# A change to a kernel

A Trainium2 kernel in raw Bass. Each change is traced through the code before it is run; then its result is given, and at the end why.

## The inputs

The reference program's inputs, by name, type and shape:

~~~text
x: float32 [16, 128, 128]
cond_1024: float32 [16, 128]
L0_cond_Wx: float32 [128, 512]
L0_cond_Wh: float32 [128, 512]
L0_cond_b: float32 [512]
L0_attn_Wq: float32 [128, 16, 64]
L0_attn_Wkv_down: float32 [128, 32]
L0_attn_Wk_up: float32 [32, 16, 64]
L0_attn_Wv_up: float32 [32, 16, 64]
L0_attn_Wout: float32 [16, 64, 128]
L0_cond2_Wz: float32 [256, 128]
L0_cond2_bz: float32 [128]
L0_cond2_Wr: float32 [256, 128]
L0_cond2_br: float32 [128]
L0_cond2_Wh: float32 [256, 128]
L0_cond2_bh: float32 [128]
L0_cond2_Wp: float32 [128, 128]
L0_cond2_bp: float32 [128]
L0_ffn_gate_w: float32 [8, 128]
L0_ffn_w1: float32 [8, 128, 512]
L0_ffn_b1: float32 [8, 512]
L0_ffn_w2: float32 [8, 512, 128]
L0_ffn_b2: float32 [8, 128]
~~~

## The kernel

This version passes the check below. Parts that the changes do not touch are left out, as marked.

~~~python
import numpy as np
import concourse.bass as bass
from concourse import mybir
from contextlib import ExitStack
B, T, D = 16, 128, 128
H, HD, LD = 16, 64, 32
E, F = 8, 512
# ... lines 8 to 92 stand in the diff
    bf16 = mybir.dt.bfloat16
    ALU = mybir.AluOpType
    ACT = mybir.ActivationFunctionType
    AX = mybir.AxisListType
    ctx = ExitStack()
    with ctx:
        def sb(name, shape, dt=f32):
            return ctx.enter_context(nc.sbuf_tensor(name, shape, dt))
# ... lines 101 to 104 left out
        ident = sb("ident", [128, 128])
        ident16 = sb("ident16", [128, 128], bf16)
# ... lines 107 to 110 left out
        cmask = sb("cmask", [128, 4, TB], bf16)
        bias = sb("bias", [128, 2, 128])
        biasP = sb("biasP", [128, 2, 128], bf16)
        b1 = sb("b1", [128, E, FC])
# ... lines 115 to 117 left out
        still = sb("still", [128, 512], bf16)
# ... lines 119 to 127 left out
        Wvo = sb("Wvo", [128, HG, D])
# ... lines 129 to 138 left out
        w1hi = sb("w1hi", [128, E, F], f16)
        w1lo = sb("w1lo", [128, E, F], f16)
        w2 = sb("w2", [128, E, FC, D])
        xT = sb("xT", [128, T * B])
        x1T = sb("x1T", [128, T * B])
# ... lines 144 to 162 left out
        latlo = sb("latlo", [128, B, T], f16)
        latNhi = sb("latNhi", [128, B, LD + 1], f16)
# ... lines 165 to 177 stand in the diff
        Wout = early[:, 2048:4096].rearrange("p (h d) -> p h d", h=H)
        WkT = early[:, 4096:4608].rearrange("p (h c) -> p h c", h=H)
        WvT = early[:, 4608:5120].rearrange("p (h c) -> p h c", h=H)
# ... lines 181 to 186 left out
        gt = sb("gt", [128, 2, E, E])
        rank = sb("rank", [128, 2, E])
        den = sb("den", [128, 2, E])
# ... lines 190 to 196 stand in the diff
        pS = pb("pS", [128, 512])
        pV = pb("pV", [128, 512])
        pC = pb("pC", [128, 512])
        pH = [pb(f"pH{n}", [128, 512]) for n in range(2)]
        pY = pb("pY", [128, 512])
# ... lines 202 to 255 left out
        lat_done = sem("lat_done")
        lat_split = sem("lat_split")
        latn_done = sem("latn_done")
        q_mm = sem("q_mm")
        q_hi = sem("q_hi")
        q_lo = sem("q_lo")
        qbd_done = sem("qbd_done")
        s_mm = sem("s_mm")
        mx_done = sem("mx_done")
        exp_done = sem("exp_done")
        pt_mm = sem("pt_mm")
        pt_done = sem("pt_done")
        pt_split = sem("pt_split")
        o_mm = sem("o_mm")
        rs_done = sem("rs_done")
        on_done = sem("on_done")
        ot_done = sem("ot_done")
        proj_mm = sem("proj_mm")
        x1_done = sem("x1_done")
# ... lines 275 to 281 left out
        route = [sem(f"route{n}") for n in range(2)]
        up_mm = sem("up_mm")
        gelu = sem("gelu")
        down_mm = sem("down_mm")
        acc_done = sem("acc_done")
        stored = [sem(f"stored{n}") for n in range(6)]
        block = ctx.enter_context(nc.Block())
        def whole(t):
            return t[tuple(slice(None) for _ in t.shape)]
        GATE = (slice(0, 3), slice(3, 4))
# ... lines 292 to 302 stand in the diff
            return TB * (p + 1)
        @block.sync
        def _(sp):
# ... lines 306 to 323 left out
            for i in range(NG):
                m, tg = visit_of(i)
                sp.wait_ge(acc_done, ORDER[(m, E - 1, tg)] + 1)
                row = (2 + i) * TOK
# ... lines 328 to 334 stand in the diff
        def _(pool):
            pool.memset(whole(bias), 0.0).then_inc(cleared, 1)
# ... lines 337 to 355 left out
            def split_latents(G):
                c = slice(GS * G, GS * G + GS)
                pool.wait_ge(lat_done, G + 1)
                pool.tensor_copy(lathi[:, :, c], latT[:, :, c]).then_inc(lat_split, 1)
                pool.wait_ge(lat_split, 2 * G + 1)
                pool.tensor_tensor(latlo[:, :, c], latT[:, :, c], lathi[:, :, c], ALU.subtract).then_inc(lat_split, 1)
                pool.wait_ge(lat_split, 2 * G + 2)
# ... lines 363 to 369 stand in the diff
                    pool.wait_ge(s_mm, n - 1)
# ... lines 371 to 377 stand in the diff
                pool.wait_ge(r_cmp, 2 * n + 1)
                pool.tensor_tensor(e, e, tri[:, :, :], ALU.mult).then_inc(r_rank, 1)
# ... lines 380 to 394 left out
        def _(pe):
            def mm(o, lhsT, rhs, start=False, stop=True):
                return nc.tensor.matmul(o, lhsT=lhsT, rhs=rhs, start=start, stop=stop, skip_group_check=True)
            def flat(t):
# ... lines 399 to 415 stand in the diff
                mm(pL[:, :, :, :].rearrange("p g s b -> p (g s b)"), biasP[:, 0, :], ind[:, :], start=True)
                if G == 0:
                    pe.wait_ge(set_lwx, 2)
                    pe.wait_ge(loaded_x0, 16)
                if G == 1:
                    pe.wait_ge(loaded_x, 16)
                for g in range(4):
                    mm(pL[:, g, :, :].rearrange("p s b -> p (s b)"), lWx[:, g, :], xT[:, G * TOK:(G + 1) * TOK])
# ... lines 424 to 435 left out
            def lat_q(G, k):
                hi, lo = (flat(t[:, GS * G + 1:GS * G + GS + 1, :]) for t in (hhi, hlo))
                pe.wait_ge(l_lo, GS * G + GS)
                if G == 0:
                    pe.wait_ge(set_kvd, 2)
# ... lines 441 to 492 stand in the diff
                if routed:
                    pe.wait_ge(r_copy, 2 * routed)
            def values(n, k):
                p, u = divmod(n, NU)
                pe.wait_ge(pt_split, n + 1)
# ... lines 498 to 521 stand in the diff
                    pe.wait_ge(set_gru, 8)
# ... lines 523 to 529 stand in the diff
            def g_step(t):
                s = t % GS
                if t % 4 == 0:
                    pe.wait_ge(g_p, t // 4 + 1)
                    for g in range(2):
                        last = mm(pG[:, g, s, :], gW1[:, g, :], gp)
# ... lines 536 to 544 left out
            def g_candidate(t):
                pe.wait_ge(g_rh, t + 1)
                W = gW1 if t % 4 == 0 else gW2
                mm(pG[:, 2, t % GS, :], W[:, 2, :], gRZ[:, 0, :]).then_inc(g_cand, 1)
            def g_propagate(t):
                pe.wait_ge(g_h, t + 1)
                mm(pG[:, 3, (t + 1) % GS, :], gWp[:, :], g8[:, t, :]).then_inc(g_prop, 1)
# ... lines 552 to 600 stand in the diff
                        last = mm(Y, hid[:, e % NHID, c, TOK * tg:TOK * (tg + 1)], w2[:, e, c, :])
                    last.then_inc(down_mm, 1)
# ... lines 603 to 609 left out
            for k in range(STEPS):
                t, g = k, k - LAG
                prop = 0 <= g < T - 1 and g % 4 == 3
# ... lines 613 to 626 stand in the diff
                if 0 <= g < T:
# ... lines 628 to 657 stand in the diff
                        last = mm(pH[0][:, LD * h:LD * (h + 1)], WqT[:, h, :], WkT[:, h, :], start=(h % 8 == 0))
                    last.then_inc(fold_qk, 1)
                if k in (4, 5):
                    for h in range(8 * (k - 4), 8 * (k - 3)):
                        q, hg = h % HQ, h // HQ
                        last = mm(pH[1][32 * q:32 * q + 32, D * hg:D * (hg + 1)], WvT[:, h, :], Wout[:, h, :], start=True)
                    last.then_inc(fold_vo, 1)
# ... lines 665 to 671 stand in the diff
        def _(act):
            A = nc.scalar.activation
            act.dma_start(whole(h0T), a["h0T"]).then_inc(loaded_h, 16)
            act.dma_start(xT[:, 0:TOK], a["xT"][:, 0:TOK]).then_inc(loaded_x0, 16)
# ... lines 676 to 689 left out
            def setup(k):
# ... lines 691 to 721 left out
                if k in (14, 15):
                    c = slice(512 * (k - 14), 512 * (k - 13))
                    act.wait_ge(set_b2lo, k - 11)
                    A(b2P[96:128, c], b2[96:128, c], ACT.Copy).then_inc(set_b2, 1)
                if k in W1_STEP:
# ... lines 727 to 741 stand in the diff
                act.wait_ge(mx_done, n + 1)
                if n == 0:
                    act.wait_ge(cleared, NCLEAR)
# ... lines 745 to 778 stand in the diff
                if t < T:
# ... lines 780 to 790 stand in the diff
                if t < T:
# ... lines 792 to 805 stand in the diff
        def _(dve):
            V = nc.vector
            V.memset(whole(still), 0.0).then_inc(set_still, 1)
# ... lines 809 to 831 left out
            def setup(k):
# ... lines 833 to 856 left out
                if k == 6:
                    V.tensor_copy(cmask[:, :, :], mask32[:, :].unsqueeze(1).to_broadcast([128, 4, TB])).then_inc(set_mask, 1)
            def lat_copy(G):
                dve.wait_ge(lat_mm, G + 1)
                if G == 0:
# ... lines 862 to 892 stand in the diff
                V.reciprocal(rs[:, :].unsqueeze(2), V_[:, :, LD:LD + 1]).then_inc(rs_done, 1)
            def normalise(n):
                dve.wait_ge(rs_done, n + 1)
# ... lines 896 to 913 stand in the diff
                h = n % 2
                dve.wait_ge(r_mm, n + 1)
                V.tensor_copy(lg[:, h, :], pV[:, 256:256 + E]).then_inc(r_copy, 1)
# ... lines 917 to 919 left out
            def route_first(n):
                h, at = n % 2, 10 * (n // 2)
                dve.wait_ge(r_copy, 2 * n + 1)
                V.tensor_reduce(lmax[:, h, :], lg[:, h, :], AX.X, ALU.max).then_inc(route[h], 1)
                li, lj = lg[:, h, :].unsqueeze(2).to_broadcast([128, E, E]), lg[:, h, :].unsqueeze(1).to_broadcast([128, E, E])
                V.tensor_tensor(eq[:, h, :, :], lj, li, ALU.is_equal).then_inc(r_cmp, 1)
                V.tensor_tensor(gt[:, h, :, :], lj, li, ALU.is_gt).then_inc(r_cmp, 1)
                dve.wait_ge(route[h], at + 1)
                V.tensor_scalar(low[:, h, :], lg[:, h, :], lmax[:, h, 0:1], None, ALU.subtract).then_inc(r_low, 1)
            def route_soft(n):
                h, at = n % 2, 10 * (n // 2)
                dve.wait_ge(r_th, n + 1)
                V.tensor_scalar(den[:, h, :], th[:, h, :], -1.0, 1.0, ALU.mult, ALU.add).then_inc(route[h], 1)
                dve.wait_ge(route[h], at + 2)
                V.reciprocal(den[:, h, :], den[:, h, :]).then_inc(route[h], 1)
                dve.wait_ge(route[h], at + 3)
                V.scalar_tensor_tensor(ex[:, h, :], th[:, h, :], 1.0, den[:, h, :], ALU.add, ALU.mult).then_inc(route[h], 1)
            def route_pick(n):
                h, at = n % 2, 10 * (n // 2)
                dve.wait_ge(route[h], at + 4)
                V.tensor_reduce(sums[:, h, 0:1], ex[:, h, :], AX.X, ALU.add).then_inc(route[h], 1)
                dve.wait_ge(r_rank, 2 * n + 2)
                V.tensor_reduce(rank[:, h, :], gt[:, h, :, :], AX.X, ALU.add).then_inc(r_ranked, 1)
                dve.wait_ge(r_ranked, n + 1)
                V.scalar_tensor_tensor(picked[:, h, :], rank[:, h, :], 2.0, ex[:, h, :], ALU.is_lt, ALU.mult).then_inc(route[h], 1)
                dve.wait_ge(route[h], at + 6)
                V.tensor_reduce(sums[:, h, 1:2], picked[:, h, :], AX.X, ALU.add).then_inc(route[h], 1)
            def route_gates(n):
                m, tg = visit_of(n)
                h, at = n % 2, 10 * (n // 2)
                dve.wait_ge(route[h], at + 7)
                V.scalar_tensor_tensor(sums[:, h, 2:3], sums[:, h, 0:1], 1.0e-9, sums[:, h, 1:2], ALU.mult, ALU.add).then_inc(route[h], 1)
# ... lines 952 to 983 stand in the diff
                if 0 <= g < T:
                    at = T if g % 4 == 0 else g - 1
                    prev, last = g8[:, at, :], T + 1
                    dve.wait_ge(g_tanh, g + 1)
# ... lines 988 to 999 stand in the diff
                    dve.wait_ge(g_b, g + 1)
                    keep = -SH / 2 if g % 4 == 0 else -0.5
                    V.scalar_tensor_tensor(ghi[:, g, :], gA[:, :], keep, gB[:, :], ALU.mult, ALU.add).then_inc(g_hi, 1)
# ... lines 1003 to 1011 left out
                if t < T:
                    dve.wait_ge(l_mul, t + 1)
# ... lines 1014 to 1023 stand in the diff
                    V.tensor_tensor(hfull[:, :], oK[:, :], lC[:, :], ALU.mult).then_inc(l_h, 1)
                    dve.wait_ge(l_h, t + 1)
                    V.tensor_tensor(hlo[:, t + 1, :], hfull[:, :], hhi[:, t + 1, :], ALU.subtract).then_inc(l_lo, 1)
# ... lines 1027 to 1043 stand in the diff
    x = {k: np.asarray(v) for k, v in inputs.items()}
# ... lines 1045 to 1047 left out
    cols = np.arange(4 * TOK) // TOK
# ... lines 1049 to 1086 left out
~~~

## The check

Each version is built for the chip and then run in the instruction-level simulator with its race detector on. The run must end, and the outputs must be finite and agree with the reference within bounds. A version can fail by a data race, a semaphore race, a deadlock, NaN or inf, wrong values, a read of memory that it has not written, or a refusal by the build. The simulator fills memory that was never written with NaN and refuses most reads of bytes that still belong to an earlier tile. The race detector takes semaphore waits and drains, with what follows from them, as order. Queue order serves between TensorE's matmuls and transposes, except in the row-tile case below; on another engine it does not order a compute instruction's write after an earlier compute instruction's read, whatever the distance. It also counts as data races, when nothing orders them, two engines on one PSUM bank and 32-partition quadrant, reads included; two matmuls from different row tiles of one tiling mode into one bank and quadrant; and two Pool instructions in which different Q7 cores both read or both write the same 16 partitions, the cores being counted from each operand's start partition. A wait on an engine's compute instruction covers its earlier compute instructions. Most reads of SBUF or PSUM bytes last written under another tensor's name are refused, padding included.

## Change 1, to the kernel above

~~~diff
--- before.py
+++ after.py
@@ -8,85 +8,96 @@
 GS = 8
 TOK = GS * B
 NG = T // GS
-TB = 16
+TB = 8
 NBLK = T // TB
 HQ = 4
 HG = H // HQ
-NU = B // 2
+NU = B // 4
 FC = F // 128
 NEG = -1.0e30
 SH = 256.0
 SW = 256.0
 SP = SH * SW
 W1_STEP = (17, 18, 19, 20, 21, 22, 23, 25)
-LAG = 30
+LAG = 18
 LAST = T + LAG
-O_S, O_T, O_V = 2, 4, 5
-O_P = (10, 13)
-NVIS = NBLK + 1
-WARM_END = 42
+O_S, O_T, O_V, O_P = 2, 4, 5, 9
+WARM_END = 30
 FOLDS = (2, 3, 4, 5)
 NHID = 8
-UPS = tuple(42 + e for e in range(E))
-DOWNS = ((46, "A", (0, 0)), (47, "A", (1, 0)), (48, "B", (2, 0)), (49, "A", (3, 0)), (50, "A", (4, 0)), (50, "B", (0, 1)),
-         (51, "A", (1, 1)), (51, "B", (2, 1)), (52, "A", (3, 1)), (52, "B", (4, 1)), (53, "B", (5, 0)), (54, "B", (5, 1)),
-         (55, "B", (6, 0)), (57, "B", (6, 1)), (59, "B", (7, 0)), (60, "B", (7, 1)))
+STEPS = LAST + 8
+TILES = [[0]] + [[2 * m - 1, 2 * m] for m in range(1, 7)] + [[13], [14], [15]]
+NVIS = len(TILES)
+UPS_ONE = (0, 0, 1, 1, 2, 2, 3, 3)
+UPS_TWO = (30, 31, 32, 33, 38, 39, 40, 41)
+FIRST_UP = {0: 30, 7: LAST - 8, 8: LAST - 4, 9: LAST}
+DOWNS_TWO = ((34, "A", 0, 0), (34, "B", 0, 1), (35, "A", 1, 0), (35, "B", 1, 1), (36, "A", 2, 0), (36, "B", 2, 1),
+             (37, "B", 3, 0), (38, "B", 3, 1), (42, "A", 4, 0), (42, "B", 4, 1), (43, "A", 5, 0), (43, "B", 5, 1),
+             (44, "A", 6, 0), (44, "B", 6, 1), (45, "B", 7, 0), (46, "B", 7, 1))
+DOWNS_FIRST = ((34, "A"), (34, "B"), (35, "A"), (35, "B"), (36, "A"), (36, "B"), (37, "B"), (38, "B"))
 def unit_at(k, o):
     q, u = divmod(k - o, TB)
     return NU * (q - 1) + u if u < NU and 1 <= q <= NBLK else None
-def half_at(k):
-    for h, o in enumerate(O_P):
-        q, r = divmod(k - o, TB)
-        if r == 0 and 1 <= q <= NBLK:
-            return 2 * (q - 1) + h
-    return None
+def period_at(k):
+    q, r = divmod(k - O_P, TB)
+    return q - 1 if r == 0 and 1 <= q <= NBLK else None
 def latents_at(k):
     return k // GS - 1 if k % GS == 0 and GS <= k <= T else None
 def visit_of(i):
-    return (i + 1) // 2, 0 if i == 0 else (i - 1) % 2
-def tiles_of(m):
-    return [i for i in (2 * m - 1, 2 * m) if 0 <= i < NG]
-def route_step(i):
-    m, tg = visit_of(i)
-    return LAST if i == NG - 1 else TB * m + (30 if i < 2 * m else 44 if 0 < i < NG - 2 else 38)
+    return [(m, tiles.index(i)) for m, tiles in enumerate(TILES) if i in tiles][0]
 def route_stages(i):
-    at = route_step(i)
-    return (at, at + 1, at + 2, at + 2, at + 2) if i >= NG - 2 else (at + 1, at + 2, at + 3, at + 4, at + 5)
-def up_step(m, e):
-    return LAST + e if m == NVIS - 1 else 150 + e if m == NVIS - 2 else TB * m + UPS[e]
+    at = GS * i + 26
+    if i > 12:
+        return at, at + (1 if i < NG - 1 else 0), at + 2 - (i == NG - 1), at + 3 - (i == NG - 1), at + 3
+    return at, at + 1, at + 2, at + 6, at + 8
+def up_tasks():
+    tasks = {}
+    for m, tiles in enumerate(TILES):
+        for e in range(E):
+            if len(tiles) == 1:
+                tasks.setdefault((FIRST_UP[m] + UPS_ONE[e], e % 2), []).append((m, e, (0, 1, 2, 3)))
+            else:
+                for half in range(2):
+                    tasks.setdefault((2 * TB * m + UPS_TWO[e], half), []).append((m, e, (2 * half, 2 * half + 1)))
+    return tasks
 def down_groups():
     groups = {}
-    for m in range(NVIS):
-        n = len(tiles_of(m))
-        if m == NVIS - 1:
+    for m, tiles in enumerate(TILES):
+        if len(tiles) == 2:
+            for at, slot, e, tg in DOWNS_TWO:
+                if m == 6 and e == 7:
+                    at, slot = 45, "AB"[tg]
+                groups.setdefault((2 * TB * m + at, slot), []).append((m, e, tg))
+        else:
             for e in range(E):
-                groups.setdefault((LAST + 3 + e, "A"), []).append((m, e, 0))
-        elif m == NVIS - 2:
-            for e in range(E):
-                groups.setdefault((up_step(m, e) + 3, "A"), []).extend((m, e, tg) for tg in range(n))
-        else:
-            for at, slot, (e, tg) in DOWNS:
-                if tg < n:
-                    groups.setdefault((TB * m + at, slot), []).append((m, e, tg))
+                at, slot = DOWNS_FIRST[e] if m == 0 else (FIRST_UP[m] + 4 + e // 2, "AB"[e % 2])
+                groups.setdefault((at, slot), []).append((m, e, 0))
     return groups
-ROUTES = {route_step(i): i for i in range(NG)}
-FIRST, THS, SOFT, PICK, GATES = ({route_stages(i)[n]: i for i in range(NG)} for n in range(5))
-UP_AT = {}
-for _m in range(NVIS):
-    for _e in range(E):
-        UP_AT.setdefault(up_step(_m, _e), []).append((_m, _e))
+ROUTES, FIRST, SOFT, PICK, GATES = ({route_stages(i)[n]: i for i in range(NG)} for n in range(5))
+UPS = up_tasks()
+UP_NO, GELUS = {}, {}
+for _at in sorted(UPS):
+    for _m, _e, _chunks in UPS[_at]:
+        UP_NO[(_m, _e, _at[1])] = len(UP_NO)
+        GELUS[(_m, _e, _at[1])] = (sum(len(c) for at in UPS for m, e, c in UPS[at] if at < _at)) + len(_chunks)
 DOWN_AT = down_groups()
 ORDER = {}
 for _at in sorted(DOWN_AT):
     for _d in DOWN_AT[_at]:
         ORDER[_d] = len(ORDER)
-STEP_OF = {ORDER[_d]: _at for (_at, _slot), _ds in DOWN_AT.items() for _d in _ds}
-STEPS = LAST + 3 + E
-def turned_at(k):
-    n = unit_at(k, O_T)
-    return (n, "C" if n % NU == NU - 1 else "H") if n is not None else None
+def gelus_before(k, half=None):
+    done = [GELUS[(m, e, h)] for (at, h), ups in UPS.items() if at < k and half in (None, h) for m, e, c in ups]
+    return max(done, default=0)
+def gelus_of(m, e):
+    return max(n for (vm, ve, h), n in GELUS.items() if (vm, ve) == (m, e))
+def downs_before(k, slot):
+    return max([ORDER[d] + 1 for (at, sl), ds in DOWN_AT.items() if sl == slot and at < k for d in ds], default=0)
+def count(at, upto):
+    return len([k for k in range(upto) if at(k) is not None])
+TO_GELU = [k for k, half in UPS if half == 0 and (k - 1, 0) not in UPS]
+TO_EXP = [TB + O_S] + [k + 1 for k, half in UPS if half == 0 and (k + 1, 0) not in UPS and k < T]
 def slots_used(m, tg):
-    return len([n for n in range(m) if n % 3 == m % 3 and tg < len(tiles_of(n))])
+    return len([n for n in range(m) if n % 3 == m % 3 and tg < len(TILES[n])])
 def build(nc, a, out):
     f32 = mybir.dt.float32
     f16 = mybir.dt.float16
@@ -165,13 +176,13 @@
         latNlo = sb("latNlo", [128, B, LD + 1], f16)
         qh = sb("qh", [128, 2, 2, B, HG, TB], f16)
         qbd = sb("qbd", [128, 2, 2, 4, HQ, 32], f16)
-        mx = sb("mx", [128, 4])
+        mx = sb("mx", [128, 2, 4])
         P = sb("P", [128, 2, 4, 128])
         PThi = sb("PThi", [128, 2, 4, 128], f16)
         PTlo = sb("PTlo", [128, 2, 4, 128], f16)
         rs = sb("rs", [128, 4])
         On = sb("On", [128, 4, LD])
-        OT = sb("OT", [128, 2, 4, 4, 32])
+        OT = sb("OT", [128, 2, NU, 4, 32])
         hid = sb("hid", [128, NHID, FC, 2 * TOK])
         early = hid[0:HD, :, :, :].rearrange("p s c t -> p (s c t)")
         WqT = early[:, 0:2048].rearrange("p (h d) -> p h d", h=H)
@@ -190,7 +201,7 @@
         ex = sb("ex", [128, 2, E])
         picked = sb("picked", [128, 2, E])
         sums = sb("sums", [128, 2, 4])
-        gates = sb("gates", [128, 2, 2, E])
+        gates = sb("gates", [128, 3, 2, E])
         acc = sb("acc", [128, 3, 2, D])
         pL = pb("pL", [128, 4, GS, B])
         pG = pb("pG", [128, 4, GS, B])
@@ -292,11 +303,11 @@
         HALVES = (0.5, 1.0)
         NCLEAR = 12
         PARTS = (0, 64, 96)
-        def S_of(L):
-            return pS[:, :].rearrange("p (j t) -> p j t", j=4)[:, :, 0:L]
+        def S_of(L, n):
+            return (pS if n % 2 else pH[0])[:, :].rearrange("p (j t) -> p j t", j=4)[:, :, 0:L]
         V_ = pV[:, 0:256].rearrange("p (j c) -> p j c", j=4)
-        def seq(t, p, h):
-            return t[:, :].rearrange("p (t b) -> p t b", b=B)[:, TB * p:TB * (p + 1), 8 * h:8 * h + 8].rearrange("p t b -> p b t")
+        def seq(t, p):
+            return t[:, :].rearrange("p (t b) -> p t b", b=B)[:, TB * p:TB * (p + 1), :].rearrange("p t b -> p b t")
         def bank_of(slot):
             return pV if slot == "A" else pY
         def keys(p):
@@ -328,7 +339,7 @@
                 sp.dma_start(out[row:row + TOK, :], acc[:, m % 3, tg, :]).then_inc(stored[2 * (m % 3) + tg], 16)
             for m in range(NVIS - 3, NVIS):
                 for tg in range(2):
-                    used = slots_used(m, tg) + (tg < len(tiles_of(m)))
+                    used = slots_used(m, tg) + (tg < len(TILES[m]))
                     if used:
                         sp.wait_ge(stored[2 * (m % 3) + tg], 16 * used)
         @block.gpsimd
@@ -363,7 +374,7 @@
             def spread_queries(n):
                 p, u = divmod(n, NU)
                 if u == 0:
-                    pool.wait_ge(q_lo, 4 * (2 * p + 2))
+                    pool.wait_ge(q_lo, HG * (p + 1))
                 if n == 0:
                     pool.wait_ge(cleared, NCLEAR)
                 if n >= 2:
@@ -371,7 +382,7 @@
                 for q in range(HQ):
                     r = slice(32 * q, 32 * q + 32)
                     pool.tensor_copy(qbd[r, n % 2, :, :, q, :],
-                                     qh[r, p % 2, :, 2 * u:2 * u + 2, :, :].rearrange("p l b (g c) t -> p l (b g) (c t)", g=2)).then_inc(qbd_done, 1)
+                                     qh[r, p % 2, :, 4 * u:4 * u + 4, :, :].rearrange("p l b g t -> p l b (g t)")).then_inc(qbd_done, 1)
                 pool.wait_ge(qbd_done, HQ * (n + 1))
             def rank_experts(n):
                 e, g = eq[:, n % 2, :, :], gt[:, n % 2, :, :]
@@ -399,17 +410,7 @@
                 return t.rearrange("p a b -> p (a b)")
             def keep_warm(k, n):
                 for _ in range(n):
-                    mm((pY if k < 8 else pH[0])[:, :], still[:, 0:128], still[:, :], start=True)
-            def before_c(k):
-                nq = len([j for j in range(k) if latents_at(j) is not None])
-                npj = len([j for j in range(k) if half_at(j) is not None])
-                turned = [turned_at(j)[0] for j in range(k) if turned_at(j) is not None and turned_at(j)[1] == "C"]
-                if nq:
-                    pe.wait_ge(q_lo, 4 * nq)
-                if npj:
-                    pe.wait_ge(x1_done, npj)
-                if turned:
-                    pe.wait_ge(pt_split, turned[-1] + 1)
+                    mm((pY if k < 8 else pH[1])[:, :], still[:, 0:128], still[:, :], start=True)
             def l_fill(G):
                 if G:
                     pe.wait_ge(l_tanh, GS * G)
@@ -441,52 +442,51 @@
                     pe.wait_ge(set_qk, 1)
                     pe.wait_ge(set_qklo, 1)
                 before = [ORDER[d] for (j, slot), ds in DOWN_AT.items() if slot == "B" and j < k for d in ds]
+                if downs_before(k, "B"):
+                    pe.wait_ge(acc_done, downs_before(k, "B"))
                 if G:
                     pe.wait_ge(lat_done, G)
-                if before:
-                    pe.wait_ge(acc_done, max(before) + 1)
                 M = pY[:, 3 * TOK:4 * TOK]
                 mm(M, Wkvdhi[:, :], hi, start=True)
                 mm(M, Wkvdhi[:, :], lo)
                 mm(M, Wkvdlo[:, :], hi).then_inc(lat_mm, 1)
-                before_c(k)
+                if count(lambda j: unit_at(j, O_T), k):
+                    pe.wait_ge(pt_split, count(lambda j: unit_at(j, O_T), k))
                 for g in range(HG):
                     Y, heads = pC[:, TOK * g:TOK * (g + 1)], slice(128 * g, 128 * (g + 1))
                     mm(Y, Wqkhi[:, heads], hi, start=True)
                     mm(Y, Wqkhi[:, heads], lo)
                     last = mm(Y, Wqklo[:, heads], hi)
                 last.then_inc(q_mm, 1)
-            def scores(n):
+            def scores(n, k):
                 p, u = divmod(n, NU)
-                L = keys(p)
+                L, S4 = keys(p), S_of(keys(p), n)
                 if n == 0:
                     pe.wait_ge(set_mask, 2)
-                pe.wait_ge(lat_split, 2 * (2 * p + 2))
+                pe.wait_ge(lat_split, 2 * (p + 1))
                 pe.wait_ge(qbd_done, HQ * (n + 1))
-                if n:
-                    pe.wait_ge(exp_done, 4 * n)
-                mm(S_of(L)[:, :, L - TB:L], ident16[:, :], cmask[:, :, :], start=True)
+                if n >= 2:
+                    pe.wait_ge(exp_done, 4 * (n - 1))
+                if n % 2:
+                    if count(period_at, k):
+                        pe.wait_ge(x1_done, count(period_at, k))
+                elif gelus_before(k, 0):
+                    pe.wait_ge(gelu, gelus_before(k, 0))
+                mm(S4[:, :, L - TB:L], ident16[:, :], cmask[:, :, :], start=True)
                 for j in range(4):
-                    b = 2 * u + j // 2
-                    S = S_of(L)[:, j, :]
+                    b = 4 * u + j
+                    S = S4[:, j, :]
                     mm(S, flat(qbd[:, n % 2, 0, j, :, :]), lathi[:, b, 0:L])
                     mm(S, flat(qbd[:, n % 2, 0, j, :, :]), latlo[:, b, 0:L])
                     last = mm(S, flat(qbd[:, n % 2, 1, j, :, :]), lathi[:, b, 0:L])
                 last.then_inc(s_mm, 1)
-            def turn_probs(n, k):
+            def turn_probs(n):
                 pe.wait_ge(exp_done, 4 * (n + 1))
-                if turned_at(k)[1] == "C":
-                    before_c(k)
-                    bank = pC
-                else:
-                    if n:
-                        pe.wait_ge(pt_split, n)
-                    ups = len([at for at in UP_AT if at < k])
-                    if ups:
-                        pe.wait_ge(gelu, 4 * ups)
-                    bank = pH[1]
+                pe.wait_ge(q_lo, HG * (n // NU + 1))
+                if n:
+                    pe.wait_ge(pt_split, n)
                 for j in range(4):
-                    last = nc.tensor.transpose(bank[:, 128 * j:128 * (j + 1)], P[:, n % 2, j, :], ident[:, :])
+                    last = nc.tensor.transpose(pC[:, 128 * j:128 * (j + 1)], P[:, n % 2, j, :], ident[:, :])
                 last.then_inc(pt_mm, 1)
             def copied(k):
                 routed = len([j for j in ROUTES if j < k])
@@ -498,24 +498,25 @@
                 pe.wait_ge(latn_done, 2 * (p + 1))
                 if n:
                     pe.wait_ge(on_done, n)
-                before = [ORDER[d] for (j, slot), ds in DOWN_AT.items() if slot == "A" and j < k for d in ds]
-                if before:
-                    pe.wait_ge(acc_done, max(before) + 1)
+                if downs_before(k, "A"):
+                    pe.wait_ge(acc_done, downs_before(k, "A"))
                 copied(k)
                 for j in range(4):
-                    b = 2 * u + j // 2
+                    b = 4 * u + j
                     mm(V_[:, j, 0:LD + 1], PThi[:, n % 2, j, :], latNhi[:, b, :], start=(j == 0))
                     mm(V_[:, j, 0:LD + 1], PThi[:, n % 2, j, :], latNlo[:, b, :])
                     last = mm(V_[:, j, 0:LD + 1], PTlo[:, n % 2, j, :], latNhi[:, b, :])
                 last.then_inc(o_mm, 1)
-            def project(hh, k):
-                pe.wait_ge(ot_done, 4 * (hh + 1))
-                if hh == 0:
+            def project(p):
+                pe.wait_ge(ot_done, NU * (p + 1))
+                if p == 0:
                     pe.wait_ge(set_vo, 1)
-                before_c(k)
+                else:
+                    pe.wait_ge(x1_done, p)
+                pe.wait_ge(exp_done, 4 * NU * (p + 1))
                 for g in range(HG):
-                    o = OT[:, hh % 2, :, :, :].rearrange("p u (b g) (c t) -> p u b g c t", g=2, c=2)[:, :, :, g // 2, g % 2, :]
-                    last = mm(pC[:, 0:TOK], Wvo[:, g, :], o.rearrange("p u b t -> p (u b) t"), start=(g == 0))
+                    o = OT[:, p % 2, :, :, TB * g:TB * (g + 1)].rearrange("p u j t -> p (u j) t")
+                    last = mm(pS[:, 0:TOK], Wvo[:, g, :], o, start=(g == 0))
                 last.then_inc(proj_mm, 1)
             def g_fill(G):
                 if G == 0:
@@ -523,7 +524,7 @@
                     pe.wait_ge(set_gbias, 6)
                 else:
                     pe.wait_ge(g_c, GS * G)
-                pe.wait_ge(x1_done, 2 * (G // 2) + 2)
+                pe.wait_ge(x1_done, G + 1)
                 mm(pG[:, :, :, :].rearrange("p g s b -> p (g s b)"), biasP[:, 1, :], ind[:, :], start=True)
                 for g in range(3):
                     mm(pG[:, g, :, :].rearrange("p s b -> p (s b)"), gWx[:, g, :], x1T[:, G * TOK:(G + 1) * TOK])
@@ -552,49 +553,43 @@
             def route_x(n, k):
                 pe.wait_ge(g_h, GS * (n + 1))
                 copied(k)
-                units = len([j for j in range(k + 1) if unit_at(j, O_V) is not None])
-                before = [ORDER[d] for (j, slot), ds in DOWN_AT.items() if slot == "A" and j <= k for d in ds]
-                pe.wait_ge(on_done, units)
-                if before:
-                    pe.wait_ge(acc_done, max(before) + 1)
+                pe.wait_ge(on_done, count(lambda j: unit_at(j, O_V), k + 1))
+                if downs_before(k + 1, "A"):
+                    pe.wait_ge(acc_done, downs_before(k + 1, "A"))
                 mm(pV[:, 256:256 + E], flat(g8[:, GS * n:GS * (n + 1), :]), gateW[:, :], start=True)
                 nc.tensor.transpose(pV[:, 384:512], x1T[:, n * TOK:(n + 1) * TOK], ident[:, :]).then_inc(r_mm, 1)
-            def expert_up(m, e, cp, k):
-                n = 2 * (E * m + e) + cp
-                turned = [turned_at(j)[0] for j in range(k + 1) if turned_at(j) is not None and turned_at(j)[1] == "H"]
-                if cp == 1 and turned:
-                    pe.wait_ge(pt_split, turned[-1] + 1)
-                if n == 0:
+            def expert_up(m, e, half, chunks, k):
+                if UP_NO[(m, e, half)] == 0:
                     pe.wait_ge(set_w1, E)
-                tiles = tiles_of(m)
+                tiles = TILES[m]
                 W = len(tiles) * TOK
                 pe.wait_ge(g_lo, GS * (tiles[-1] + 1))
-                if n >= 2:
-                    pe.wait_ge(gelu, 2 * (n - 1))
+                if gelus_before(k, half):
+                    pe.wait_ge(gelu, gelus_before(k, half))
+                if half == 0 and count(lambda j: unit_at(j, O_S), k):
+                    pe.wait_ge(exp_done, 4 * count(lambda j: unit_at(j, O_S), k - 1))
                 hi, lo = (flat(t[:, GS * tiles[0]:GS * (tiles[-1] + 1), :]) for t in (ghi, glo))
-                for c in range(2):
-                    Y, cols = pH[cp][:, 256 * c:256 * c + W], slice(128 * (2 * cp + c), 128 * (2 * cp + c + 1))
-                    mm(Y, w1hi[:, e, cols], hi, start=(c == 0))
+                for at, c in enumerate(chunks):
+                    Y, cols = pH[half][:, W * at:W * (at + 1)], slice(128 * c, 128 * (c + 1))
+                    mm(Y, w1hi[:, e, cols], hi, start=(at == 0))
                     mm(Y, w1hi[:, e, cols], lo)
                     last = mm(Y, w1lo[:, e, cols], hi)
                 last.then_inc(up_mm, 1)
             def experts_down(k, slot):
                 for at, (m, e, tg) in enumerate(DOWN_AT[(k, slot)]):
                     n = ORDER[(m, e, tg)]
-                    pe.wait_ge(gelu, 4 * (E * m + e + 1))
+                    pe.wait_ge(gelu, gelus_of(m, e))
                     if n == 0:
                         pe.wait_ge(set_b2, 6)
                         pe.wait_ge(set_ones, 4)
                     if at == 0:
-                        before = [ORDER[d] for (j, sl), ds in DOWN_AT.items() if sl == slot and j < k for d in ds]
-                        if before:
-                            pe.wait_ge(acc_done, max(before) + 1)
-                        units = len([j for j in range(k) if unit_at(j, O_V) is not None])
+                        if downs_before(k, slot):
+                            pe.wait_ge(acc_done, downs_before(k, slot))
                         if slot == "A":
-                            pe.wait_ge(on_done, units)
+                            pe.wait_ge(on_done, count(lambda j: unit_at(j, O_V), k))
                             copied(k)
                         else:
-                            pe.wait_ge(lat_done, len([j for j in range(k + 1) if latents_at(j) is not None]))
+                            pe.wait_ge(lat_done, count(latents_at, k + 1))
                     Y = bank_of(slot)[:, D * at:D * (at + 1)]
                     mm(Y, onesP[:, :], b2P[:, D * e:D * (e + 1)], start=(at == 0))
                     for c in range(FC):
@@ -613,14 +608,14 @@
                 if 0 <= g < T:
                     g_step(g)
                 if unit_at(k, O_T) is not None:
-                    turn_probs(unit_at(k, O_T), k)
+                    turn_probs(unit_at(k, O_T))
                 if unit_at(k, O_V) is not None:
                     values(unit_at(k, O_V), k)
                 elif LAG <= k < WARM_END:
                     keep_warm(k, 3)
-                if half_at(k) is not None and k % TB == O_P[1]:
-                    project(half_at(k), k)
-                if latents_at(k) is not None and k % TB == 0:
+                if period_at(k) is not None:
+                    project(period_at(k))
+                if latents_at(k) is not None:
                     lat_q(latents_at(k), k)
                 if (k, "A") in DOWN_AT:
                     experts_down(k, "A")
@@ -628,30 +623,23 @@
                     g_candidate(g)
                 if t < T:
                     l_step(t)
+                for m, e, chunks in UPS.get((k, 0), []):
+                    expert_up(m, e, 0, chunks, k)
                 if (g + 1) % GS == 0 and 0 <= g + 1 < T:
                     g_fill((g + 1) // GS)
-                    if prop:
-                        g_propagate(g)
-                    prop = False
-                for m, e in UP_AT.get(k, []):
-                    expert_up(m, e, 0, k)
-                if prop and k in UP_AT:
+                if prop and ((k, 0) in UPS or (g + 1) % GS == 0):
                     g_propagate(g)
                     prop = False
                 if (k, "B") in DOWN_AT:
                     experts_down(k, "B")
                 if prop:
                     g_propagate(g)
-                if latents_at(k) is not None and k % TB != 0:
-                    lat_q(latents_at(k), k)
-                if half_at(k) is not None and k % TB != O_P[1]:
-                    project(half_at(k), k)
+                if t % GS == GS - 1 and t + 1 < T:
+                    l_fill((t + 1) // GS)
+                for m, e, chunks in UPS.get((k, 1), []):
+                    expert_up(m, e, 1, chunks, k)
                 if k in ROUTES:
                     route_x(ROUTES[k], k)
-                if t % GS == GS - 1 and t + 1 < T:
-                    l_fill((t + 1) // GS)
-                for m, e in UP_AT.get(k, []):
-                    expert_up(m, e, 1, k)
                 if k in (2, 3):
                     pe.wait_ge(loaded_fold, 4 * 16)
                     for h in range(8 * (k - 2), 8 * (k - 1)):
@@ -665,7 +653,7 @@
                 if k < WARM_END:
                     keep_warm(k, 0 if k in FOLDS else 2)
                 if unit_at(k, O_S) is not None:
-                    scores(unit_at(k, O_S))
+                    scores(unit_at(k, O_S), k)
                 if k < LAG:
                     keep_warm(k, 0 if k in FOLDS else 2)
         @block.scalar
@@ -727,15 +715,14 @@
                     e = W1_STEP.index(k)
                     act.wait_ge(loaded_moe, 4 * 16)
                     A(w1hi[:, e, :], w1[:, e, :], ACT.Copy, scale=SW).then_inc(set_w1hi, 1)
-                if k == 20:
+                if k == 12:
                     act.wait_ge(loaded_h, 16)
                     A(gp, h0T[:, :], ACT.Copy).then_inc(g_p, 1)
-            def q_copy(G):
-                par, t0 = (G // 2) % 2, GS * (G % 2)
-                act.wait_ge(q_mm, G + 1)
-                if G >= 4:
-                    act.wait_ge(qbd_done, HQ * NU * (G // 2 - 1))
-                A(qh[:, par, 0, :, :, t0:t0 + GS], pC[:, :].rearrange("p (g s b) -> p b g s", g=HG, b=B),
+            def q_copy(p):
+                act.wait_ge(q_mm, p + 1)
+                if p >= 2:
+                    act.wait_ge(qbd_done, HQ * NU * (p - 1))
+                A(qh[:, p % 2, 0, :, :, :], pC[:, :].rearrange("p (g s b) -> p b g s", g=HG, b=B),
                   ACT.Copy, scale=1.0 / SP).then_inc(q_hi, 1)
             def exps(n):
                 L = keys(n // NU)
@@ -745,34 +732,33 @@
                 if n >= 2:
                     act.wait_ge(pt_mm, n - 1)
                 for j in range(4):
-                    A(P[:, n % 2, j, 0:L], S_of(L)[:, j, :], ACT.Exp, bias=mx[:, j:j + 1]).then_inc(exp_done, 1)
-            def pt_copy(n, k):
+                    A(P[:, n % 2, j, 0:L], S_of(L, n)[:, j, :], ACT.Exp, bias=mx[:, n % 2, j:j + 1]).then_inc(exp_done, 1)
+            def pt_copy(n):
                 act.wait_ge(pt_mm, n + 1)
                 if n >= 2:
                     act.wait_ge(o_mm, n - 1)
-                bank = pC if turned_at(k)[1] == "C" else pH[1]
-                A(PThi[:, n % 2, :, :].rearrange("p j q -> p (j q)"), bank[:, :], ACT.Copy, scale=SH).then_inc(pt_done, 1)
-            def activate(m, e, cp):
-                n = 2 * (E * m + e) + cp
+                A(PThi[:, n % 2, :, :].rearrange("p j q -> p (j q)"), pC[:, :], ACT.Copy, scale=SH).then_inc(pt_done, 1)
+            def activate(m, e, half, chunks):
+                n = UP_NO[(m, e, half)]
                 act.wait_ge(up_mm, n + 1)
                 if n == 0:
                     act.wait_ge(loaded_moe, 4 * 16)
-                if cp == 0 and E * m + e >= NHID:
-                    act.wait_ge(down_mm, max(ORDER[(m - 1, e, tg)] for tg in range(len(tiles_of(m - 1)))) + 1)
-                W = TOK * len(tiles_of(m))
-                for c in range(2):
-                    A(hid[:, e % NHID, 2 * cp + c, 0:W], pH[cp][:, 256 * c:256 * c + W], ACT.Gelu,
-                      bias=b1[:, e, 2 * cp + c:2 * cp + c + 1], scale=1.0 / SP).then_inc(gelu, 1)
+                if m:
+                    act.wait_ge(down_mm, max(ORDER[(m - 1, e, tg)] for tg in range(len(TILES[m - 1]))) + 1)
+                W = TOK * len(TILES[m])
+                for at, c in enumerate(chunks):
+                    A(hid[:, e % NHID, c, 0:W], pH[half][:, W * at:W * (at + 1)], ACT.Gelu,
+                      bias=b1[:, e, c:c + 1], scale=1.0 / SP).then_inc(gelu, 1)
             for k in range(STEPS):
                 t, g = k, k - LAG
                 if 0 <= g < T:
                     act.wait_ge(g_rz, g + 1)
                     A(gT[:, :, :], pG[:, 0:2, g % GS, :], ACT.Tanh, scale=1.0 / SP).then_inc(g_tanh, 1)
-                for m, e in UP_AT.get(k - 1, []):
-                    activate(m, e, 0)
-                early = unit_at(k, O_T) is not None and k >= LAG and k - 1 not in UP_AT
+                for m, e, chunks in UPS.get((k - 1, 0), []):
+                    activate(m, e, 0, chunks)
+                early = unit_at(k, O_T) is not None and k >= LAG and (k - 1, 0) not in UPS
                 if early:
-                    pt_copy(unit_at(k, O_T), k)
+                    pt_copy(unit_at(k, O_T))
                 if 0 <= g < T:
                     act.wait_ge(g_cand, g + 1)
                     A(gC[:, :], pG[:, 2, g % GS, :], ACT.Tanh, scale=1.0 / SP).then_inc(g_c, 1)
@@ -780,11 +766,11 @@
                     act.wait_ge(l_gates, t + 1)
                     A(lT[:, 0:4, :], pL[:, :, t % GS, :], ACT.Tanh, scale=1.0 / SP).then_inc(l_tanh, 1)
                 if unit_at(k, O_T) is not None and not early:
-                    pt_copy(unit_at(k, O_T), k)
+                    pt_copy(unit_at(k, O_T))
                 if unit_at(k - 1, O_S) is not None:
                     exps(unit_at(k - 1, O_S))
-                for m, e in UP_AT.get(k - 1, []):
-                    activate(m, e, 1)
+                for m, e, chunks in UPS.get((k - 1, 1), []):
+                    activate(m, e, 1, chunks)
                 if 0 <= g < T - 1 and g % 4 == 3:
                     act.wait_ge(g_prop, g // 4 + 1)
                     A(gp, pG[:, 3, (g + 1) % GS, :], ACT.Tanh, scale=1.0 / SP).then_inc(g_p, 1)
@@ -792,14 +778,14 @@
                     act.wait_ge(l_c, t + 1)
                     A(lC[:, :], lT[:, 4, :], ACT.Tanh, scale=0.5).then_inc(l_tc, 1)
                 setup(k)
-                if k % TB == O_S + NU and TB < k < T + 2 * TB:
+                if k in TO_GELU:
                     A(spare[:, 0:1], still[:, 0:1], ACT.Gelu)
-                if k % TB == O_S and k <= T + O_S:
+                if k in TO_EXP:
                     A(spare[:, 1:2], still[:, 0:1], ACT.Exp)
                 if latents_at(k) is not None:
                     q_copy(latents_at(k))
-                if k in THS:
-                    n = THS[k]
+                if k in FIRST:
+                    n = FIRST[k]
                     act.wait_ge(r_low, n + 1)
                     A(th[:, n % 2, :], low[:, n % 2, :], ACT.Tanh, scale=0.5).then_inc(r_th, 1)
         @block.vector
@@ -862,31 +848,29 @@
                     dve.wait_ge(cleared, NCLEAR)
                 V.tensor_scalar(latT[:, :, GS * G:GS * G + GS], pY[:, 3 * TOK:4 * TOK].rearrange("p (s b) -> p b s", b=B),
                                 1.0 / SP, None, ALU.mult).then_inc(lat_done, 1)
-            def q_rest(G, groups):
-                par, t0 = (G // 2) % 2, GS * (G % 2)
-                dve.wait_ge(q_hi, G + 1)
-                for g in groups:
-                    V.scalar_tensor_tensor(qh[:, par, 1, :, g, t0:t0 + GS],
+            def q_rest(p):
+                dve.wait_ge(q_hi, p + 1)
+                for g in range(HG):
+                    V.scalar_tensor_tensor(qh[:, p % 2, 1, :, g, :],
                                            pC[:, TOK * g:TOK * (g + 1)].rearrange("p (s b) -> p b s", b=B), 1.0 / SP,
-                                           qh[:, par, 0, :, g, t0:t0 + GS], ALU.mult, ALU.subtract).then_inc(q_lo, 1)
+                                           qh[:, p % 2, 0, :, g, :], ALU.mult, ALU.subtract).then_inc(q_lo, 1)
             def turn_latents(p, whole_t, turned):
-                j = p // 2
+                j = p // 4
                 rows = slice(32 * j, 32 * j + 32)
-                dve.wait_ge(lat_split, 2 * (2 * p + 2))
+                dve.wait_ge(lat_split, 2 * (p + 1))
                 if p:
                     dve.wait_ge(o_mm, NU * p)
                 V.transpose(turned[rows, :, 0:LD], whole_t[rows, :, 32 * j:32 * j + 32]).then_inc(latn_done, 1)
             def maximum(n):
                 dve.wait_ge(s_mm, n + 1)
-                if n:
-                    dve.wait_ge(exp_done, 4 * n)
-                V.tensor_reduce(mx[:, :], S_of(keys(n // NU)), AX.X, ALU.max, negate=True).then_inc(mx_done, 1)
-            def pt_rest(n, k):
+                if n >= 2:
+                    dve.wait_ge(exp_done, 4 * (n - 1))
+                V.tensor_reduce(mx[:, n % 2, :], S_of(keys(n // NU), n), AX.X, ALU.max, negate=True).then_inc(mx_done, 1)
+            def pt_rest(n):
                 dve.wait_ge(pt_done, n + 1)
                 if n >= 2:
                     dve.wait_ge(o_mm, n - 1)
-                bank = pC if turned_at(k)[1] == "C" else pH[1]
-                V.scalar_tensor_tensor(PTlo[:, n % 2, :, :].rearrange("p j q -> p (j q)"), bank[:, :], SH,
+                V.scalar_tensor_tensor(PTlo[:, n % 2, :, :].rearrange("p j q -> p (j q)"), pC[:, :], SH,
                                        PThi[:, n % 2, :, :].rearrange("p j q -> p (j q)"), ALU.mult, ALU.subtract).then_inc(pt_split, 1)
             def invert(n):
                 dve.wait_ge(o_mm, n + 1)
@@ -896,18 +880,17 @@
                 V.tensor_tensor(On[:, :, :], V_[:, :, 0:LD], rs[:, :].unsqueeze(2).to_broadcast([128, 4, LD]),
                                 ALU.mult).then_inc(on_done, 1)
             def turn_values(n):
-                hh, u = divmod(n, 4)
+                p, u = divmod(n, NU)
                 dve.wait_ge(on_done, n + 1)
-                if hh >= 2:
-                    dve.wait_ge(proj_mm, hh - 1)
-                V.transpose(OT[:, hh % 2, u, :, :], On[:, :, :]).then_inc(ot_done, 1)
-            def add_x(hh):
-                p, h = divmod(hh, 2)
-                dve.wait_ge(proj_mm, hh + 1)
-                if hh == 0:
+                if p >= 2:
+                    dve.wait_ge(proj_mm, p - 1)
+                V.transpose(OT[:, p % 2, u, :, :], On[:, :, :]).then_inc(ot_done, 1)
+            def add_x(p):
+                dve.wait_ge(proj_mm, p + 1)
+                if p == 0:
                     dve.wait_ge(loaded_x, 16)
                     dve.wait_ge(loaded_x0, 16)
-                V.tensor_tensor(seq(x1T, p, h), pC[:, 0:TOK].rearrange("p (b t) -> p b t", b=8), seq(xT, p, h),
+                V.tensor_tensor(seq(x1T, p), pS[:, 0:TOK].rearrange("p (b t) -> p b t", b=B), seq(xT, p),
                                 ALU.add).then_inc(x1_done, 1)
             def route_copy(n):
                 m, tg = visit_of(n)
@@ -952,32 +935,35 @@
                 dve.wait_ge(route[h], at + 8)
                 V.reciprocal(sums[:, h, 3:4], sums[:, h, 2:3]).then_inc(route[h], 1)
                 dve.wait_ge(route[h], at + 9)
-                V.tensor_scalar(gates[:, m % 2, tg, :], picked[:, h, :], sums[:, h, 3:4], None, ALU.mult).then_inc(route[h], 1)
+                V.tensor_scalar(gates[:, m % 3, tg, :], picked[:, h, :], sums[:, h, 3:4], None, ALU.mult).then_inc(route[h], 1)
             def combine(k, slot):
                 dve.wait_ge(down_mm, ORDER[DOWN_AT[(k, slot)][-1]] + 1)
                 for at, (m, e, tg) in enumerate(DOWN_AT[(k, slot)]):
                     if e == 0:
-                        i = tiles_of(m)[tg]
+                        i = TILES[m][tg]
                         dve.wait_ge(route[i % 2], 10 * (i // 2 + 1))
                         dve.wait_ge(r_copy, 2 * (i + 1))
                     else:
                         dve.wait_ge(acc_done, ORDER[(m, e - 1, tg)] + 1)
-                    V.scalar_tensor_tensor(acc[:, m % 3, tg, :], bank_of(slot)[:, D * at:D * (at + 1)], gates[:, m % 2, tg, e:e + 1],
+                    V.scalar_tensor_tensor(acc[:, m % 3, tg, :], bank_of(slot)[:, D * at:D * (at + 1)], gates[:, m % 3, tg, e:e + 1],
                                            acc[:, m % 3, tg, :], ALU.mult, ALU.add).then_inc(acc_done, 1)
             def between(k):
                 if unit_at(k, O_T) is not None:
-                    pt_rest(unit_at(k, O_T), k)
+                    pt_rest(unit_at(k, O_T))
                 if unit_at(k, O_V) is not None:
                     normalise(unit_at(k, O_V))
                     turn_values(unit_at(k, O_V))
+                if k in GATES:
+                    route_gates(GATES[k])
                 if (k, "A") in DOWN_AT:
                     combine(k, "A")
-                for stage, part in ((FIRST, route_first), (SOFT, route_soft), (PICK, route_pick), (GATES, route_gates)):
-                    if k in stage and stage[k] < NG - 2:
-                        part(stage[k])
-                if TB < k <= T + O_S + 1 and k % TB == O_S:
+                if k in FIRST:
+                    route_first(FIRST[k])
+                if k in SOFT:
+                    route_soft(SOFT[k])
+                if k % TB == 1 and TB < k <= T + 1:
                     turn_latents(k // TB - 1, lathi, latNhi)
-                if TB < k <= T + O_S + 1 and k % TB == O_S + 1:
+                if k % TB == 2 and TB < k <= T + 2:
                     turn_latents(k // TB - 1, latlo, latNlo)
             for k in range(STEPS):
                 t, g = k, k - LAG
@@ -988,12 +974,18 @@
                     V.scalar_tensor_tensor(gRZ[:, :, :], gT[:, :, :], 1.0, g8[:, at:last + 1:last - at, :],
                                            ALU.add, ALU.mult).then_inc(g_rh, 1)
                     V.scalar_tensor_tensor(gA[:, :], gT[:, 1, :], -1.0, prev, ALU.add, ALU.mult).then_inc(g_a, 1)
-                if latents_at(k) is not None and k % TB == 0:
+                if (k - 1, "B") in DOWN_AT:
+                    combine(k - 1, "B")
+                if latents_at(k) is not None:
                     lat_copy(latents_at(k))
+                if latents_at(k - 1) is not None:
+                    q_rest(latents_at(k - 1))
+                if period_at(k) is not None:
+                    add_x(period_at(k))
                 if unit_at(k - 1, O_S) is not None:
                     maximum(unit_at(k - 1, O_S))
-                if half_at(k) is not None and k % TB == O_P[1]:
-                    add_x(half_at(k))
+                if k in PICK:
+                    route_pick(PICK[k])
                 if 0 <= g < T:
                     dve.wait_ge(g_c, g + 1)
                     V.tensor_tensor(gB[:, :], gRZ[:, 1, :], gC[:, :], ALU.mult).then_inc(g_b, 1)
@@ -1014,10 +1006,6 @@
                     V.scalar_tensor_tensor(lT[:, 4, :], lP[:, 1, :], 0.5, lP[:, 0, :], ALU.mult, ALU.add).then_inc(l_c, 1)
                 if k >= LAG:
                     between(k)
-                if latents_at(k - 1) is not None:
-                    q_rest(latents_at(k - 1), range(HG) if k % TB == 1 else range(0, HG // 2))
-                if latents_at(k - 2) is not None and k % TB != 2:
-                    q_rest(latents_at(k - 2), range(HG // 2, HG))
                 if t < T:
                     dve.wait_ge(l_tc, t + 1)
                     V.tensor_tensor(hhi[:, t + 1, :], oK[:, :], lC[:, :], ALU.mult).then_inc(l_hi, 1)
@@ -1027,17 +1015,9 @@
                 setup(k)
                 if k < LAG:
                     between(k)
-                if half_at(k) is not None and k % TB != O_P[1]:
-                    add_x(half_at(k))
-                if latents_at(k) is not None and k % TB != 0:
-                    lat_copy(latents_at(k))
                 if k in ROUTES:
                     route_copy(ROUTES[k])
-                for stage, part in ((FIRST, route_first), (SOFT, route_soft), (PICK, route_pick), (GATES, route_gates)):
-                    if k in stage and stage[k] >= NG - 2:
-                        part(stage[k])
-                if (k, "B") in DOWN_AT:
-                    combine(k, "B")
+            combine(STEPS - 1, "B")
 def kernel(**inputs):
     import concourse.bacc as _bacc
     from concourse.bass_utils import run_bass_kernel_spmd as _run
~~~

### Trace

1. The diff, hunk by hunk.
 - Constants: TB 16→8, NU 8→4, LAG 30→18, one projection per period. New TILES, UPS, GELUS, DOWN_AT and helper counts. New `route_stages`, with ROUTES and FIRST to GATES built from it.
 - Buffers: `mx` gets two slots, OT is sized by NU, `gates` gets three slots. `S_of` takes pS for odd units and pH[0] for even ones.
 - Pool: `spread_queries` takes four batches per unit and waits q_lo per period.
 - PE: `keep_warm` moves to pH[1]. `before_c` is gone. `lat_q`, `scores`, `turn_probs` (pC only), `values`, `project` (pS), `g_fill`, `route_x`, `expert_up` and `experts_down` get new waits. The step order changes.
 - ACT: `q_copy`, `exps`, `pt_copy` and `activate` are rewritten, the gp copy moves to k 12, and the `th` activation is keyed on FIRST.
 - DVE: `q_rest`, `turn_latents`, `maximum`, `add_x` and the routing stages move. B combines run one step late. The special loop for the last two routes is removed.

2. pS and pH[0] under `scores`. Units sit at `divmod(k - 2, 8)`, so n=0..3 run at k=10..13 and n=4 at k=18. For n>=2 the wait is `exp_done, 4 * (n - 1)`, so n=2 waits for 4, meaning exps of unit 0 are done. Those exps followed `mx_done`, so the DVE read is covered as well. Does `project` collide with pS? Project(0) at k=17 waits exp_done 16, and scores(5) at k=19 waits x1_done 1. Closed by those two waits.

3. pH[0] shared with `expert_up` half 0. That code waits `exp_done` for units before k-1 only. Is the unit at k-1 ever an even one? Two-tile ups fall at 16m+30..33 and 16m+38..41, which are 6, 7, 0, 1 mod 8. Units lie at 2..5 mod 8, and the one at 5 is odd, in pS. At k=46 the count runs through step 44, the last even unit. In the other direction, even scores wait `gelus_before(k, 0)`. The tail ups (138 onward) come after the last unit, at 133. Closed.

4. `mx` and P. `maximum(n)` waits exp_done 4(n-1), so exps(n-2) have finished with slot n%2. `exps(n)` waits pt_mm n-1 before rewriting P. Closed.

5. pC. `lat_q` at k=8(G+1) waits pt_split for every earlier turned unit. `turn_probs(n)` waits q_lo HG*(p+1) and pt_split n. With G=1 at k=16, the turned units are 0..3 (k=12..15), so it waits for 4. These close both directions.

6. `turn_latents(p)` at k=8p+9 reads 32 columns, including later groups. Can Pool write group p+1 meanwhile? Its copy waits lat_done p+2, which the DVE raises at k=8p+16, after the transpose on its own queue. A wait on an engine's compute instruction covers its earlier compute instructions. Writing latN waits o_mm 4p, whose last producer is at k=8p+8. Closed.

7. pY and the late B combine. PE's `lat_q` at k waits acc_done for B at j<k. The DVE runs `combine(k - 1, "B")` early in step k, before `lat_copy`. ORDER sorts A(k), B(k), A(k+1), and the DVE combines in that order. The last group is (LAST+7, "B"), with STEPS=154 and LAST=146, so it sits at 153 and is taken by `combine(STEPS - 1, "B")`. The order is consistent.

8. Expert timing. m=6 (tiles 11 and 12) needs g_lo 104, raised at k=121, and its ups begin at 126. m=9 needs 128, raised at k=145, and starts at 146. No up waits on a later step.

9. Routing, first trip. For i=0, at=26, so the stages are ROUTES 26, FIRST 27, SOFT 28, PICK 32, GATES 34. `route_copy(0)` runs at the end of DVE step 26, and `route_first(0)` in `between(27)`. Its wait `dve.wait_ge(r_copy, 2 * n + 1)` is for 1, already issued. Middle trip i=7: 82 and 83, the same order. i=13: 130, 131, 132, 133, 133, with PICK ahead of `between`'s GATES. i=14: 138, 139, 140, 141, 141. All are ordered.

10. Routing, last trip. For i=15, at = 8*15+26 = 146. The second entry is `at + (1 if i < NG - 1 else 0)`, which is 146. So ROUTES and FIRST both map 146 to 15. What order do the two parts have inside DVE step 146? The loop prints `if k >= LAG: between(k)`, then hhi and hfull under `t < T`, then `setup(k)`, and only then `if k in ROUTES: route_copy(ROUTES[k])`. Inside `between`, `if k in FIRST: route_first(FIRST[k])` has no exclusion for the last tile. `route_first(15)` therefore stands on the DVE queue ahead of `route_copy(15)`.

11. Can the wait be met otherwise? `route_first(15)` opens with `dve.wait_ge(r_copy, 31)`. The printed producer is `V.tensor_copy(lg[:, h, :], ...).then_inc(r_copy, 1)` in `route_copy`. The wait of 2*(i+1) in `combine` and of `2 * routed` in `copied` show two increments per tile. Tiles 0..14 give 30. The 31st comes from `route_copy(15)`, behind the blocked wait. The Trainium skill states that each engine has its own instruction stream and synchronises only through semaphores, so the DVE cannot pass this wait to reach the copy. The old code placed stages for i >= NG-2 after `route_copy` in the same step. That block is removed, and its order goes with it.

12. Does anything fail before step 146? `project(15)` is at k=137, and its `x1_done` waits run in order. g_fill(0) at k=17 waits x1_done 1 after project(0) in the same step. The qbd copy has shapes [32, 2, 4, 32] on both sides. `keep_warm` on pH[1] from k=8 follows `lat_q(0)`, whose l_lo wait covers DVE work through step 6. The Wvo copies themselves are in omitted lines. The host mask for TB=8 is also left out, and no failure is inferred from it.

13. Weighing. The buffer changes close under printed waits. The self-wait in DVE step 146 holds on every schedule: r_copy stops at 30 while the DVE needs 31. The remaining routing, combines and final stores depend on it. The forecast is that the kernel stops on this cycle.

Verdict before the run: it deadlocks (chance of passing: 3 in 100).

### Result

The version deadlocked.

~~~text
DeadlockException: Deadlock detected!
simulate(): machine quiescent with 31 timeline(s) still parked — deadlock:
  core 0 I-109: parked on SemWait { wait: SyncWait { sync_type: semaphore, id: 185, ant_name: Some("acc_done"), wait_mode: sem_ge_imm, wait_value: Some(120), wait_reg: None }, receive_overhead_ns: 0 }
  core 0 I-11846: parked on SemWait { wait: SyncWait { sync_type: semaphore, id: 175, ant_name: Some("r_low"), wait_mode: sem_ge_imm, wait_value: Some(16), wait_reg: None }, receive_overhead_ns: 8 }
  core 0 I-16378: parked on SemWait { wait: SyncWait { sync_type: semaphore, id: 174, ant_name: Some("r_copy"), wait_mode: sem_ge_imm, wait_value: Some(31), wait_reg: None }, receive_overhead_ns: 7 }
  core 0 I-710: parked on SemWait { wait: SyncWait { sync_type: semaphore, id: 177, ant_name: Some("r_cmp"), wait_mode: sem_ge_imm, wait_value: Some(31), wait_reg: None }, receive_overhead_ns: 35 }
[cut]
~~~

## Trying a fix

Steps 10 and 11 found it: `r_copy` 31 is the DVE wait in `route_first(15)`. `r_low` 16 (ACT) and `r_cmp` 31 (Pool) await increments behind it, and `acc_done` 120 (SP) awaits tile 14's last combine. FIRST must follow ROUTES; one step later supplies that.

~~~diff
--- before.py
+++ after.py
@@ -49,5 +49,5 @@
     at = GS * i + 26
     if i > 12:
-        return at, at + (1 if i < NG - 1 else 0), at + 2 - (i == NG - 1), at + 3 - (i == NG - 1), at + 3
+        return at, at + 1, at + 2 - (i == NG - 1), at + 3 - (i == NG - 1), at + 3
     return at, at + 1, at + 2, at + 6, at + 8
 def up_tasks():
~~~

Tile 15 is copied at the end of DVE step 146, and `route_first` and `route_soft` follow in that order in step 147. The `th` activation at the end of ACT step 147 needs only `r_low` and PE work through step 146, so no new cycle appears. PICK 148 and GATES 149 still precede the combine at 150. No count or buffer changes. What remains is a fault in the tail, or a race or wrong value hidden by the deadlock. Chance of passing: 84 in 100.

The patched version passed the check.

The pass confirms that one step between tile 15's copy and its first stage ends the stop, with no second fault in the check; it was not run on a chip. This is a cure: the copy now stands ahead of the wait. `route_first(15)` and `route_soft(15)` now share DVE step 147, where the DVE queue waits for the `th` activation at the end of ACT step 147. That wait can be met, because `route_first(15)` raises `r_low` ahead of it.

## Why change 1 failed

The deciding rule is in-order issue: an engine cannot pass its own wait to reach the increment behind it. The Trainium skill's PSUM page calls the VectorE queue strict FIFO, so a chip would hang too (not run).

In the earlier passing kernel, ROUTES and FIRST also coincided for the last two tiles, but `between` skipped their stages and a loop placed after `route_copy` ran them.

The trace in hindsight. The forecast of a deadlock was right, and steps 10 and 11 decided it. The message prints the wait but not the count that r_copy had reached. The second increment of r_copy per tile stands in left-out lines; step 11 inferred it from the waits of `combine` and `copied`. Step 12 rested on unprinted ACT setup for pH[1] and left the host mask open; the stop itself does not check values, but the patched version passes with both unchanged. The buffer arguments of steps 2 to 7 agree with that pass.

To carry over. When a schedule table puts two stages of one tile in the same step, check that the producing call precedes the waiting call on that engine's queue, above all for the last tile with its own arithmetic and after a special ordering loop was removed.
